# Attention program, GpSimd root-finding block: chain-link totals behind the completion waits

A Trainium2 kernel in raw Bass, reviewed for correctness before it was run.

## The reference

~~~python
import numpy as np
import jax
import jax.numpy as jnp
def _softmax(x, axis=-1):
    return jax.nn.softmax(x, axis=axis)
def _gelu(x):
    return jax.nn.gelu(x, approximate=True)
def _silu(x):
    return jax.nn.silu(x)
def _sigmoid(x):
    return jax.nn.sigmoid(x)
def _layernorm(x, axis=-1, eps=1e-05):
    m = jnp.mean(x, axis=axis, keepdims=True)
    v = jnp.var(x, axis=axis, keepdims=True)
    return (x - m) / jnp.sqrt(v + eps)
def _scatter_add(tgt, idx, src, axis=0):
    return tgt.at[idx].add(src)
def _segment_sum(src, seg, n):
    return jax.ops.segment_sum(src, seg, n)
kernel_name = 'mk_flamingo_gated_d1_seqx_r4_268260'
def setup_inputs(seed: int=0):
    np.random.seed(seed)
    _w = jnp.asarray
    def _rec_inputs():
        import jax
        import jax.numpy as jnp
        _rk = jax.random.key(seed)
        x = -0.0002928 + 1 * jax.random.normal(jax.random.fold_in(_rk, 1), (16, 512, 256), jnp.float32)
        _lenS = 512 - jax.random.randint(jax.random.fold_in(_rk, 7), (16,), 0, max(1, 512 // 4) + 1, jnp.int32)
        _lenS2 = 1601 - jax.random.randint(jax.random.fold_in(_rk, 8), (16,), 0, max(1, 1601 // 4) + 1, jnp.int32)
        _ctx_1024P = jax.random.normal(jax.random.fold_in(_rk, 11), (16, 16, 256), jnp.float32)
        _ctx_1024c = jax.random.dirichlet(jax.random.fold_in(_rk, 511), 0.3 * jnp.ones((16,), jnp.float32), (16, 1601))
        _ctx_1024t = jnp.einsum('bsk,bkd->bsd', _ctx_1024c, _ctx_1024P)
        _ctx_1024t = _ctx_1024t * jax.lax.rsqrt(jnp.mean(jnp.square(_ctx_1024t)) + 1e-12) * 0.953939
        ctx_1024 = -1.39393e-06 + 0.999914 * (_ctx_1024t + 0.3 * jax.random.normal(jax.random.fold_in(_rk, 611), (16, 1601, 256), jnp.float32))
        _g = jax.random.normal(jax.random.fold_in(_rk, 9001), (2, 1), jnp.float32)
        _g = jnp.sign(_g) * jnp.maximum(jnp.abs(_g), 1.0) + (_g == 0) * 1.0
        g_xattn = _g[0]
        g_ffn = _g[1]
        return (x, ctx_1024, g_xattn, g_ffn)
    x, ctx_1024, g_xattn, g_ffn = _rec_inputs()
    def _L0_xattn_setup():
        import jax, jax.numpy as jnp
        import numpy as np
        D_MODEL = 256
        N_HEADS = 16
        HEAD_DIM = D_MODEL // N_HEADS
        def sparsemax(x):
            x = x - jnp.max(x, axis=-1, keepdims=True)
            zs = -jnp.sort(-x, axis=-1)
            L = x.shape[-1]
            rho = jnp.arange(1, L + 1, dtype=x.dtype)
            cssv = jnp.cumsum(zs, axis=-1) - 1.0
            support = zs > cssv / rho
            k = jnp.maximum(jnp.sum(support, axis=-1, keepdims=True), 1)
            tau = jnp.take_along_axis(cssv, k - 1, axis=-1) / k.astype(x.dtype)
            return jnp.clip(x - tau, 0.0)
        def _split_heads(x):
            B, L, _ = x.shape
            return x.reshape(B, L, N_HEADS, HEAD_DIM).transpose(0, 2, 1, 3)
        key = jax.random.key(seed)
        ks = jax.random.split(key, 11)
        B, L = (2, 512)
        s = 0.02
        inp = {'q': jax.random.normal(ks[0], (B, L, D_MODEL), jnp.float32), 'k': jax.random.normal(ks[1], (B, L, D_MODEL), jnp.float32), 'v': jax.random.normal(ks[2], (B, L, D_MODEL), jnp.float32), 'Wq': jax.random.normal(ks[3], (D_MODEL, D_MODEL), jnp.float32) * s, 'bq': jnp.zeros((D_MODEL,), jnp.float32), 'Wk': jax.random.normal(ks[4], (D_MODEL, D_MODEL), jnp.float32) * s, 'bk': jnp.zeros((D_MODEL,), jnp.float32), 'Wv': jax.random.normal(ks[5], (D_MODEL, D_MODEL), jnp.float32) * s, 'bv': jnp.zeros((D_MODEL,), jnp.float32), 'Wo': jax.random.normal(ks[6], (D_MODEL, D_MODEL), jnp.float32) * s, 'bo': jnp.zeros((D_MODEL,), jnp.float32)}
        return inp
    _L0_xattn_all = _L0_xattn_setup()
    _L0_xattn_in = {k: v for k, v in _L0_xattn_all.items() if k in ('Wq', 'bq', 'Wk', 'bk', 'Wv', 'bv', 'Wo', 'bo')}
    del _L0_xattn_all
    def _L0_ffn_setup():
        import jax, jax.numpy as jnp
        import numpy as np
        D, H, E, K = (256, 256, 8, 2)
        def _moe(x, router_w, w_in, b_in, w_out, b_out):
            B, S, Dm = x.shape
            T = B * S
            x2 = x.reshape(T, Dm)
            logits = x2 @ router_w
            probs = jax.nn.softmax(logits, axis=-1)
            top_p, top_e = jax.lax.top_k(probs, K)
            flat_e = top_e.reshape(-1)
            flat_p = top_p.reshape(-1)
            tok = jnp.repeat(jnp.arange(T), K)
            order = jnp.argsort(flat_e)
            se, sp, st = (flat_e[order], flat_p[order], tok[order])
            xd = x2[st]
            N = xd.shape[0]
            h = jnp.zeros((N, H), x.dtype)
            for e in range(E):
                m = (se == e)[:, None]
                h = h + jnp.where(m, jax.nn.gelu(xd @ w_in[e] + b_in[e]), 0.0)
            y = jnp.zeros((N, Dm), x.dtype)
            for e in range(E):
                m = (se == e)[:, None]
                y = y + jnp.where(m, h @ w_out[e] + b_out[e], 0.0)
            y = y * sp[:, None]
            out = jnp.zeros((T, Dm), x.dtype).at[st].add(y)
            return out.reshape(B, S, Dm)
        key = jax.random.key(seed)
        ks = jax.random.split(key, 5)
        s = lambda k, shape, scale: jax.random.normal(k, shape, dtype=jnp.float32) * scale
        return {'input_batch': s(ks[0], (2, 128, D), 1.0), 'router_w': s(ks[1], (D, E), D ** (-0.5)), 'w_in': s(ks[2], (E, D, H), D ** (-0.5)), 'b_in': jnp.zeros((E, H), jnp.float32), 'w_out': s(ks[3], (E, H, D), H ** (-0.5)), 'b_out': jnp.zeros((E, D), jnp.float32)}
    _L0_ffn_all = _L0_ffn_setup()
    _L0_ffn_in = {k: v for k, v in _L0_ffn_all.items() if k in ('router_w', 'w_in', 'b_in', 'w_out', 'b_out')}
    del _L0_ffn_all
    return {'x': x, 'ctx_1024': ctx_1024, 'g_xattn': g_xattn, 'g_ffn': g_ffn, 'L0_xattn_Wq': _L0_xattn_in['Wq'], 'L0_xattn_bq': _L0_xattn_in['bq'], 'L0_xattn_Wk': _L0_xattn_in['Wk'], 'L0_xattn_bk': _L0_xattn_in['bk'], 'L0_xattn_Wv': _L0_xattn_in['Wv'], 'L0_xattn_bv': _L0_xattn_in['bv'], 'L0_xattn_Wo': _L0_xattn_in['Wo'], 'L0_xattn_bo': _L0_xattn_in['bo'], 'L0_ffn_router_w': _L0_ffn_in['router_w'], 'L0_ffn_w_in': _L0_ffn_in['w_in'], 'L0_ffn_b_in': _L0_ffn_in['b_in'], 'L0_ffn_w_out': _L0_ffn_in['w_out'], 'L0_ffn_b_out': _L0_ffn_in['b_out']}
def reference(x, ctx_1024, g_xattn, g_ffn, L0_xattn_Wq, L0_xattn_bq, L0_xattn_Wk, L0_xattn_bk, L0_xattn_Wv, L0_xattn_bv, L0_xattn_Wo, L0_xattn_bo, L0_ffn_router_w, L0_ffn_w_in, L0_ffn_b_in, L0_ffn_w_out, L0_ffn_b_out):
    import jax
    import jax.numpy as jnp
    def _L0_xattn_ref(q, k, v, Wq, bq, Wk, bk, Wv, bv, Wo, bo):
        import jax, jax.numpy as jnp
        import numpy as np
        D_MODEL = 256
        N_HEADS = 16
        HEAD_DIM = D_MODEL // N_HEADS
        def sparsemax(x):
            x = x - jnp.max(x, axis=-1, keepdims=True)
            zs = -jnp.sort(-x, axis=-1)
            L = x.shape[-1]
            rho = jnp.arange(1, L + 1, dtype=x.dtype)
            cssv = jnp.cumsum(zs, axis=-1) - 1.0
            support = zs > cssv / rho
            k = jnp.maximum(jnp.sum(support, axis=-1, keepdims=True), 1)
            tau = jnp.take_along_axis(cssv, k - 1, axis=-1) / k.astype(x.dtype)
            return jnp.clip(x - tau, 0.0)
        def _split_heads(x):
            B, L, _ = x.shape
            return x.reshape(B, L, N_HEADS, HEAD_DIM).transpose(0, 2, 1, 3)
        qh = _split_heads(q @ Wq + bq)
        kh = _split_heads(k @ Wk + bk)
        vh = _split_heads(v @ Wv + bv)
        scale = HEAD_DIM ** (-0.5)
        scores = jnp.einsum('bhqd,bhkd->bhqk', qh, kh) * scale
        attn = sparsemax(scores)
        out = jnp.einsum('bhqk,bhkd->bhqd', attn, vh)
        B, L = (q.shape[0], q.shape[1])
        out = out.transpose(0, 2, 1, 3).reshape(B, L, D_MODEL)
        return out @ Wo + bo
    def _L0_ffn_ref(input_batch, router_w, w_in, b_in, w_out, b_out):
        import jax, jax.numpy as jnp
        import numpy as np
        D, H, E, K = (256, 256, 8, 2)
        def _moe(x, router_w, w_in, b_in, w_out, b_out):
            B, S, Dm = x.shape
            T = B * S
            x2 = x.reshape(T, Dm)
            logits = x2 @ router_w
            probs = jax.nn.softmax(logits, axis=-1)
            top_p, top_e = jax.lax.top_k(probs, K)
            flat_e = top_e.reshape(-1)
            flat_p = top_p.reshape(-1)
            tok = jnp.repeat(jnp.arange(T), K)
            order = jnp.argsort(flat_e)
            se, sp, st = (flat_e[order], flat_p[order], tok[order])
            xd = x2[st]
            N = xd.shape[0]
            h = jnp.zeros((N, H), x.dtype)
            for e in range(E):
                m = (se == e)[:, None]
                h = h + jnp.where(m, jax.nn.gelu(xd @ w_in[e] + b_in[e]), 0.0)
            y = jnp.zeros((N, Dm), x.dtype)
            for e in range(E):
                m = (se == e)[:, None]
                y = y + jnp.where(m, h @ w_out[e] + b_out[e], 0.0)
            y = y * sp[:, None]
            out = jnp.zeros((T, Dm), x.dtype).at[st].add(y)
            return out.reshape(B, S, Dm)
        return _moe(input_batch, router_w, w_in, b_in, w_out, b_out)
    x = x + jnp.tanh(g_xattn[0]) * _L0_xattn_ref(_layernorm(x, axis=-1), ctx_1024, ctx_1024, L0_xattn_Wq, L0_xattn_bq, L0_xattn_Wk, L0_xattn_bk, L0_xattn_Wv, L0_xattn_bv, L0_xattn_Wo, L0_xattn_bo)
    x = x + jnp.tanh(g_ffn[0]) * _L0_ffn_ref(_layernorm(x, axis=-1), L0_ffn_router_w, L0_ffn_w_in, L0_ffn_b_in, L0_ffn_w_out, L0_ffn_b_out)
    return x
_drawn_inputs = setup_inputs
def setup_inputs(seed=0):
    import zlib
    import numpy as np
    out = dict(_drawn_inputs(seed))
    spreads = {'L0_xattn_bq': (0.0, 0.1),
     'L0_xattn_bk': (0.0, 0.8),
     'L0_xattn_bv': (0.0, 0.1),
     'L0_xattn_bo': (0.0, 0.1),
     'L0_ffn_b_in': (0.0, 0.291),
     'L0_ffn_b_out': (0.0, 0.1)}
    factors = {}
    for name, (base, spread) in spreads.items():
        noise = np.random.default_rng([zlib.crc32(name.encode()), seed]).standard_normal(out[name].shape)
        drawn = base * np.exp(spread * noise) if base else spread * noise
        out[name] = jnp.asarray(drawn.astype(out[name].dtype))
    for name, factor in factors.items():
        out[name] = (out[name] * factor).astype(out[name].dtype)
    return out
~~~

## The kernel before

This version failed with a data race:

~~~text
RaceCondition: Single-core race (core 0)
READ(a_over) without proper synchronization with prior op WRITE(a_over) which is Pool instruction #120, but this READ is only synchronized with Pool instructions through #119.
Prior Instruction I-9619 :  PL TensorScalarPtr out=[dt.float32@a_over_set:[[4, 128], [1, 4]]] in=[dt.float32@a_excess_set+28:[[32, 128], [1, 4]], -1] op0=AluOpType.add reverse0=False op1=AluOpType.bypass reverse1=False apply_transpose=False is_tensor_scalar_addr=False is_scalar_tensor_tensor=False is_tensor_tensor_scan=False negate_second_output=False  update:S[a_pool_chain]++1
Current Instruction I-9622 :  PL TensorTensor out=[dt.float32@a_far_off_set:[[4, 128], [1, 4]]] in=[dt.float32@a_over_set:[[4, 128], [1, 4]], dt.float32@a_over_set:[[4, 128], [1, 4]]] op=AluOpType.mult 
  Fi
~~~

Parts that the change does not touch are left out, as marked.

~~~python
from contextlib import ExitStack
import concourse.bass as bass
from concourse import mybir
F32 = mybir.dt.float32
BF16 = mybir.dt.bfloat16
I32 = mybir.dt.int32
U32 = mybir.dt.uint32
ALU = mybir.AluOpType
ACT = mybir.ActivationFunctionType
AX = mybir.AxisListType
P = 128
BATCH, QUERIES, KEYS, DIM = 16, 512, 1601, 256
HEADS, HEAD_DIM = 16, 16
EXPERTS, HIDDEN = 8, 256
SCALE = HEAD_DIM ** -0.5
EPS = 1e-5
HALVES = DIM // P
TILES = QUERIES // P
KCHUNKS = -(-KEYS // P)
LAST_KEYS = KEYS - (KCHUNKS - 1) * P
BANK = 512
KEY_PIECES = [(c, min(c + BANK, KEYS)) for c in range(0, KEYS, BANK)]
K_PARTS = [0, 1, 2, 0, 1, 0]
Q_PARTS = [0, 0, 0, 1, 1, 2]
GROUPS = len(K_PARTS)
SCORE_ROWS = GROUPS * HEAD_DIM
TAU_ROWS = 3
CHUNKS = 38
RUNS = [(KEYS * c // CHUNKS, KEYS * (c + 1) // CHUNKS) for c in range(CHUNKS)]
CAND = CHUNKS * 8
FIRST, SECOND = 2, 4
ROUNDS = 4
EXACT = 3e-5
BEFORE_LAST = 3e-4
GENERAL_STEPS = 26
def project_program(nc, x, ctx_t, wq, bq, wk, bk, wv, bv, ident_in, q_parts, k_parts, v_heads):
    with ExitStack() as ctx:
        def sb(name, shape, dt=F32):
            return ctx.enter_context(nc.sbuf_tensor("p_" + name, shape, dt))
        def sem(name):
            return ctx.enter_context(nc.semaphore("p_" + name))
        RING = 5
        ring = ctx.enter_context(nc.psum_tensor("p_ring", [P, RING, BANK], F32))
# ... lines 44 to 92 left out
        NJ = len(jobs)
# ... lines 94 to 227 left out
        def _(dve):
            dve.wait_ge(weights, 16 * 9)
            LINKS = 5 + 2
# ... lines 231 to 282 left out
def attend_program(nc, q_parts, k_parts, v_heads, ident_in, o_parts):
    N = BATCH * HEADS
    U = 6
    SLOTS = 3
    RING = 3
    LAG = 3
    S_PIECES = [(t, lo, min(lo + 2 * BANK, KEYS)) for t in range(TILES) for lo in range(0, KEYS, 2 * BANK)]
    T_PIECES = [range(c, min(c + 2, KCHUNKS)) for c in range(0, KCHUNKS, 2)]
    NS, NT = len(S_PIECES), len(T_PIECES)
# ... lines 292 to 320 left out
    with ExitStack() as ctx:
        def sb(name, shape, dt=F32):
            return ctx.enter_context(nc.sbuf_tensor("a_" + name, shape, dt))
        def sem(name):
            return ctx.enter_context(nc.semaphore("a_" + name))
        ring = ctx.enter_context(nc.psum_tensor("a_ring", [P, RING, 2 * BANK], F32))
        out_ps = ctx.enter_context(nc.psum_tensor("a_out", [P, BANK], F32))
        turn_ps = ctx.enter_context(nc.psum_tensor("a_turn", [P, BANK], F32))
# ... lines 329 to 394 left out
        SETUP = 5 + TILES
        LOADS = len(K_PARTS) + len(Q_PARTS) + 2
# ... lines 397 to 491 left out
            with pe.Fori(1, N // U) as g:
                for u in range(U):
                    step(g * U + u, u, g)
            for i in range(N // U * U, N + LAG + 1):
                step(i, i % U, i // U)
        @block.scalar
        def _(act):
            act.wait_ge(setup, SETUP)
            def measure_excess(i, u, r):
                if r == 0:
                    act.wait_ge(guessed, i + 1)
                else:
                    act.wait_ge(tau_tried, (ROUNDS - 1) * i + r)
                for t in range(TILES):
                    w, into = (SECOND, junk_act0) if r == 0 else (8, junk_act)
                    ins = nc.scalar.activation(into[:, t].rearrange("p (a b) -> p a b", a=CHUNKS), cand[:, u % SLOTS, t, :, 0:w], ACT.Relu,
                                               bias=ntau[:, u % 2, t:t + 1], accum_out=excess[:, u % 2, r, t:t + 1])
                ins.then_inc(excess_made, 1)
            def step(i, u):
                do_s, do_t = has(i, 0), has(i, LAG)
                ut = (u - LAG) % U
                if do_s and (not isinstance(i, int) or i >= SLOTS):
                    act.wait_ge(settled, i - SLOTS + 1)
                turn_at = ("s", 1) if do_s else ("t", 0)
                for g, own in enumerate(groups(do_s, do_t)):
                    for kind, n, place in own:
                        seq = before(i) + place
                        at = ring[:, slot(i, place)]
                        if (kind, n) == turn_at and do_t:
                            act.wait_ge(tau_turned, i - LAG + 1)
                            nc.scalar.copy(q_st[SCORE_ROWS:SCORE_ROWS + TAU_ROWS, ut], turn_ps[SCORE_ROWS:SCORE_ROWS + TAU_ROWS]).then_inc(tau_in_q, 1)
                        if kind == "t" and (not isinstance(i, int) or i > LAG):
                            act.wait_ge(products, NT * (i - LAG - 1) + n + 1)
                        act.wait_ge(piece_made, seq + 1)
                        if kind == "s":
                            t, lo, hi = S_PIECES[n]
                            nc.scalar.copy(scores[:, u % SLOTS, t, lo:hi], at[:, 0:hi - lo]).then_inc(piece_used, 1)
                        else:
                            rows = P if T_PIECES[n][-1] < KCHUNKS - 1 else LAST_KEYS
                            w = len(T_PIECES[n]) * BANK
                            nc.scalar.activation(attn[0:rows, n, 0:w], at[0:rows, 0:w], ACT.Relu).then_inc(piece_used, 1)
                    if g == 0 and has(i, LAG + 1):
                        o_slot = (u - LAG - 1) % 2
                        act.wait_ge(products, NT * (i - LAG))
                        if not isinstance(i, int) or i > LAG + 2:
                            act.wait_ge(out_stored[o_slot], 32 * (i - LAG - 1 - o_slot))
                        nc.scalar.copy(o_sb[:, o_slot], out_ps[:]).then_inc(out_copied, 1)
                    if g == 0 and has(i, 2):
                        measure_excess(i - 2, (u - 2) % U, ROUNDS - 1)
                    if g > 0 and has(i, 1):
                        measure_excess(i - 1, (u - 1) % U, g - 1)
            walk(act, step)
        @block.vector
        def _(dve):
            nc.vector.memset(k_st[SCORE_ROWS:SCORE_ROWS + TAU_ROWS], 1.0).then_inc(setup, 1)
            nc.vector.memset(ones[:], 1.0).then_inc(setup, 1)
            nc.vector.memset(zeros[:], 0.0).then_inc(setup, 1)
            for t in range(TILES):
                nc.vector.memset(weigh[:, t:t + 1], 2.0 ** t).then_inc(setup, 1)
            nc.vector.memset(out_ps[:], 0.0).then_inc(setup, 1)
            nc.vector.memset(flag[:], 0.0).then_inc(chain, 1)
            dve.wait_ge(ident_loaded, 16)
            nc.vector.tensor_copy(ident[:], ident_f[:]).then_inc(setup, 1)
            dve.wait_ge(setup, SETUP)
            dve.wait_ge(chain, 1)
            unsettled = dve.alloc_register("unsettled")
            bits = dve.alloc_register("bits")
            steps_left = dve.alloc_register("steps_left")
            V = nc.vector
            def view(tile, values, width, n):
                flat = tile[:, n * width:(n + 1) * width]
                return flat.rearrange("p (a b) -> p a b", a=CHUNKS) if len(values.shape) == 3 else flat
            def zeros_like(values):
                return (zeros[:].unsqueeze(2) if len(values.shape) == 3 else zeros[:]).broadcast_to(list(values.shape))
            def measure_own(t, values, width, nt):
                return V.scalar_tensor_tensor(out=view(junk, values, width, TILES + t), in0=values, scalar=nt[:, t:t + 1], in1=zeros_like(values), op0=ALU.add, op1=ALU.max,
                                              accum_out=own_excess[:, t:t + 1])
            def measure_count(t, values, width, nt, into):
                return V.scalar_tensor_tensor(out=view(junk, values, width, t), in0=values, scalar=nt[:, t:t + 1], in1=zeros_like(values), op0=ALU.add, op1=ALU.is_gt,
                                              accum_out=into)
            def start(i, u, link):
                c, nt = cand[:, u % SLOTS], ntau[:, u % 2]
                if not isinstance(i, int) or i >= 2:
                    dve.wait_ge(tau_split, i - 1)
                    dve.sem_inc(passed, 1)
                V.tensor_reduce(tops[:, u % 2].rearrange("p r t -> p t r"), c[:, :, :, 0:8:7].rearrange("p t c r -> p t r c"), AX.X, ALU.max, negate=True)
                yield from link(V.tensor_reduce(w1[:], c[:, :, :, 0], AX.X, ALU.add))
                yield from link(V.tensor_scalar(nt, w1[:], -1.0 / CHUNKS, None, ALU.mult))
                for t in range(TILES):
                    measure_own(t, c[:, t, :, 0:FIRST], CHUNKS * FIRST, nt)
                    ins = measure_count(t, c[:, t, :, 0:FIRST], CHUNKS * FIRST, nt, count[:, t:t + 1])
                yield from link(ins)
                e = own_excess[:]
                V.scalar_tensor_tensor(out=w2[:], in0=e, scalar=1.0, in1=e, op0=ALU.subtract, op1=ALU.mult)
                yield from link(V.tensor_scalar(w1[:], e, 1.0, None, ALU.add))
                yield from link(V.scalar_tensor_tensor(out=w1[:], in0=count[:], scalar=1.0, in1=w1[:], op0=ALU.max, op1=ALU.mult))
                yield from link(V.reciprocal(w1[:], w1[:]))
                yield from link(V.scalar_tensor_tensor(out=w3[:], in0=w2[:], scalar=-2.0, in1=w1[:], op0=ALU.mult, op1=ALU.mult))
                V.tensor_tensor(nt, nt, w3[:], ALU.add).then_inc(guessed, 1)
                yield
                dve.wait_ge(guessed, i + 1)
                for t in range(TILES):
                    ins = measure_count(t, c[:, t, :, 0:SECOND], CHUNKS * SECOND, nt, count4[:, t:t + 1])
                yield from link(ins)
                yield from link(V.tensor_scalar(count4[:], count4[:], 1.0, None, ALU.max))
                V.reciprocal(per_count[:, u % 2], count4[:]).then_inc(counted, 1)
            def slope(i, u, link):
                dve.wait_ge(fall_made, i + 1)
                yield from link(V.tensor_scalar(w1[:], fall[:], 1e-30, None, ALU.max))
                V.reciprocal(per_fall[:], w1[:]).then_inc(inv_made, 1)
            FIRST_LINKS, LAST_LINKS = 2 + 1 + 4 + 2 + 1, 2
            def links_before(i):
                if isinstance(i, int):
                    return 1 + FIRST_LINKS * min(max(0, i - 1), N) + LAST_LINKS * min(max(0, i - 2), N)
                return i * (FIRST_LINKS + LAST_LINKS) + (1 - FIRST_LINKS - 2 * LAST_LINKS)
            def general_path(sc, nt, lead):
                dve.sem_clear(general)
                links = [0]
                def link(ins):
                    links[0] += 1
                    ins.then_inc(general, 1)
                    dve.wait_ge(general, links[0])
                def mark(ins):
                    links[0] += 1
                    ins.then_inc(general, 1)
                every = zeros[:].broadcast_to([P, KEYS])
                mark(V.scalar_tensor_tensor(out=junk[:], in0=sc, scalar=nt, in1=every, op0=ALU.add, op1=ALU.max, accum_out=g_excess[:]))
                link(V.scalar_tensor_tensor(out=junk2[:], in0=sc, scalar=nt, in1=every, op0=ALU.add, op1=ALU.is_gt, accum_out=g_count[:]))
                link(V.tensor_scalar(g_count[:], g_count[:], 1.0, None, ALU.max))
                mark(V.reciprocal(g_count[:], g_count[:]))
                link(V.tensor_scalar(g_over1[:], g_excess[:], 1.0, None, ALU.subtract))
                mark(V.tensor_tensor(g_miss[:], g_over1[:], g_over1[:], ALU.mult))
                link(V.tensor_tensor(g_move[:], g_over1[:], g_count[:], ALU.mult))
                link(V.tensor_scalar(flag[:, 0:1], g_miss[:], EXACT ** 2, None, ALU.is_gt))
                link(V.tensor_tensor(nt, nt, g_move[:], ALU.subtract))
                mark(V.scalar_tensor_tensor(out=nt, in0=lead, scalar=1.0, in1=nt, op0=ALU.add, op1=ALU.min))
                link(V.transpose(flag_t[:], flag[:]))
                mark(V.scalar_tensor_tensor(out=nt, in0=lead, scalar=1.0 / KEYS, in1=nt, op0=ALU.add, op1=ALU.max))
                for q in range(P // 32):
                    ins = V.tensor_copy(flag_row[:, q], flag_t[32 * q:32 * q + 1])
                link(ins)
                with nc.allow_low_precision(reason="counts up to 128 are exact as integers"):
                    link(V.tensor_reduce(flag_i[:], flag_row[:], AX.XY, ALU.add))
                dve.reg_load(unsettled, flag_i[:])
                dve.reg_sub(steps_left, steps_left, 1)
                dve.reg_mul(unsettled, unsettled, steps_left)
            def settle(i, u, link):
                dve.wait_ge(bad_counted, i + 1)
                yield from link(V.scalar_tensor_tensor(out=tile_bits[:], in0=turn_ps[0:1, 0:TILES], scalar=1.0, in1=weigh[0:1], op0=ALU.min, op1=ALU.mult, accum_out=bit_sum[:]))
                yield from link(V.tensor_copy(bad_bits[:], bit_sum[:]))
                dve.sem_inc(passed, 1)
                yield
                yield
                dve.reg_load(bits, bad_bits[:])
                with dve.If(dve.snap(bits) > 0):
                    with dve.Fori(0, TILES) as t:
                        sc = scores[:, u % SLOTS, bass.ds(t, 1)].rearrange("p a b -> p (a b)")
                        nt, lead = ntau[:, u % 2, bass.ds(t, 1)], tops[:, u % 2, 0, bass.ds(t, 1)]
                        dve.reg_alu(unsettled, bits, 1, ALU.bitwise_and)
                        dve.reg_alu(bits, bits, 1, ALU.logical_shift_right)
                        dve.reg_mov(steps_left, GENERAL_STEPS + 1)
                        with dve.While(lambda: dve.snap(unsettled) > 0):
                            general_path(sc, nt, lead)
                dve.sem_inc(settled, 1)
            def step(i, u):
                made = [links_before(i)]
                def link(ins):
                    made[0] = made[0] + 1
                    ins.then_inc(chain, 1)
                    own = made[0]
                    yield
                    dve.wait_ge(chain, own)
                def beside(t):
                    last, prev = (u - 2) % U, (u - 1) % U
                    if t == 0 and has(i, 1):
                        dve.wait_ge(cand_made, i)
                        yield from start(i - 1, prev, link)
                    if t == 2 and has(i, 2):
                        yield from settle(i - 2, last, link)
                    if t == 3 and has(i, 1):
                        yield from slope(i - 1, prev, link)
                    dve.sem_inc(passed, 1)
                for t in range(TILES):
                    side = beside(t)
                    if has(i, 0):
                        dve.wait_ge(piece_used, before(i) + score_place(2 * t + 1, has(i, LAG)) + 1)
                        dve.sem_inc(passed, 1)
                        for c, (lo, hi) in enumerate(RUNS):
                            ins = V.max(cand[:, u % SLOTS, t, c], scores[:, u % SLOTS, t, lo:hi])
                            if c % 2:
                                next(side, None)
                        if t == TILES - 1:
                            ins.then_inc(cand_made, 1)
                    for _ in side:
                        pass
            walk(dve, step)
        @block.gpsimd
        def _(pool):
            pool.wait_ge(setup, SETUP)
            G = nc.gpsimd
            FIRST_LINKS, LAST_LINKS = 5 + 3 + 7, 4 + 3
            def links_before(i):
                if isinstance(i, int):
                    return FIRST_LINKS * min(max(0, i - 1), N) + LAST_LINKS * min(max(0, i - 2), N)
                return i * (FIRST_LINKS + LAST_LINKS) - FIRST_LINKS - 2 * LAST_LINKS
            def step(i, u):
                made = [links_before(i)]
                def link(ins):
                    made[0] = made[0] + 1
                    ins.then_inc(pool_chain, 1)
                    pool.wait_ge(pool_chain, made[0])
                    pool.sem_inc(passed_pool, 1)
                def last_step(i, u):
                    nt = ntau[:, u % 2]
                    pool.wait_ge(excess_made, ROUNDS * i + ROUNDS)
                    pool.sem_inc(passed_pool, 1)
                    link(G.tensor_scalar(over[:], excess[:, u % 2, ROUNDS - 1], -1.0, None, ALU.add))
                    G.tensor_tensor(far_off[:], over[:], over[:], ALU.mult)
                    link(G.tensor_tensor(move[:], over[:], inv[:], ALU.mult))
                    G.tensor_scalar(far_off[:], far_off[:], BEFORE_LAST ** 2, None, ALU.is_gt)
                    link(G.tensor_tensor(nt, nt, move[:], ALU.subtract))
                    link(G.tensor_tensor(cut_off[:], tops[:, u % 2, 1], nt, ALU.subtract))
                    link(G.tensor_scalar(cut_off[:], cut_off[:], 0.0, None, ALU.is_lt))
                    G.tensor_tensor(bad[:], cut_off[:], far_off[:], ALU.add).then_inc(bad_ready, 1)
                def second(i, u):
                    e, nt, ntop = excess[:, u % 2, 0], ntau[:, u % 2], tops[:, u % 2, 0]
                    pool.wait_ge(guessed, i + 1)
                    pool.sem_inc(passed_pool, 1)
                    G.tensor_tensor(depth[:], nt, ntop, ALU.subtract)
                    pool.wait_ge(counted, i + 1)
                    pool.sem_inc(passed_pool, 1)
                    pool.wait_ge(excess_made, ROUNDS * i + 1)
                    pool.sem_inc(passed_pool, 1)
                    link(G.tensor_scalar(over[:], e, 3.0, -1.0, ALU.min, ALU.add))
                    G.tensor_tensor(newton[:], over[:], per_count[:, u % 2], ALU.mult)
                    link(G.tensor_scalar(bend[:], over[:], -0.25, 0.5, ALU.mult, ALU.add))
                    G.tensor_tensor(depth[:], depth[:], newton[:], ALU.subtract)
                    link(G.tensor_tensor(bend[:], bend[:], over[:], ALU.mult))
                    link(G.tensor_tensor(bend[:], bend[:], newton[:], ALU.mult))
                    link(G.tensor_tensor(depth[:], depth[:], bend[:], ALU.subtract))
                    link(G.tensor_scalar(depth[:], depth[:], 1.0 / KEYS, 1.0, ALU.max, ALU.min))
                    G.tensor_tensor(nt, depth[:], ntop, ALU.add).then_inc(tau_tried, 1)
                def third(i, u):
                    e, nt = excess[:, u % 2], ntau[:, u % 2]
                    link(G.tensor_scalar(e_bound[:], e[:, 0], 0.25, 4.0, ALU.max, ALU.min))
                    G.tensor_tensor(model[:], e_bound[:], per_count[:, u % 2], ALU.mult)
                    pool.wait_ge(excess_made, ROUNDS * i + 2)
                    pool.sem_inc(passed_pool, 1)
                    link(G.tensor_scalar(over[:], e[:, 1], 1.5, -1.0, ALU.min, ALU.add))
                    G.tensor_scalar(bend[:], over[:], -0.5, 1.0, ALU.mult, ALU.add)
                    link(G.tensor_tensor(newton[:], over[:], model[:], ALU.mult))
                    link(G.tensor_tensor(move[:], newton[:], bend[:], ALU.mult))
                    G.tensor_tensor(nt, nt, move[:], ALU.subtract).then_inc(tau_tried, 1)
                    G.tensor_tensor(weight[:], move[:], model[:], ALU.mult)
                    G.tensor_tensor(square[:], move[:], move[:], ALU.mult)
                def slope(i, u):
                    e, nt = excess[:, u % 2], ntau[:, u % 2]
                    pool.wait_ge(excess_made, ROUNDS * i + 3)
                    pool.sem_inc(passed_pool, 1)
                    link(G.tensor_tensor(fall[:], e[:, 1], e[:, 2], ALU.subtract))
                    G.tensor_tensor(fall[:], fall[:], weight[:], ALU.mult).then_inc(fall_made, 1)
                    G.tensor_scalar(over[:], e[:, 2], -1.0, None, ALU.add)
                    pool.wait_ge(inv_made, i + 1)
                    pool.sem_inc(passed_pool, 1)
                    link(G.tensor_tensor(inv[:], square[:], per_fall[:], ALU.mult))
                    link(G.tensor_scalar(inv[:], inv[:], 0.5, 2.0, ALU.max, ALU.min))
                    link(G.tensor_tensor(inv[:], inv[:], model[:], ALU.mult))
                    link(G.tensor_tensor(move[:], over[:], inv[:], ALU.mult))
                    G.tensor_tensor(nt, nt, move[:], ALU.subtract).then_inc(tau_tried, 1)
                def divide_up(i, u):
                    nt = ntau[:, u % 2]
                    pool.wait_ge(settled, i + 1)
                    pool.sem_inc(passed_pool, 1)
                    pool.wait_ge(tau_turned, i)
                    pool.sem_inc(passed_pool, 1)
                    link(G.tensor_copy(split[:, :, 0], nt))
                    link(G.tensor_tensor(rest[:], nt, split[:, :, 0], ALU.subtract))
                    link(G.tensor_copy(split[:, :, 1], rest[:]))
                    G.tensor_tensor(split[:, :, 2], rest[:], split[:, :, 1], ALU.subtract).then_inc(tau_split, 1)
                if has(i, 2):
                    last_step(i - 2, (u - 2) % U)
                if has(i, 1):
                    second(i - 1, (u - 1) % U)
                    third(i - 1, (u - 1) % U)
                if has(i, 2):
                    divide_up(i - 2, (u - 2) % U)
                if has(i, 1):
                    slope(i - 1, (u - 1) % U)
            walk(pool, step)
def experts_program(nc, x, g_attn, g_ffn, wo, bo, o_parts, router_w, w_in, b_in, w_out, b_out, ident_in, out):
    with ExitStack() as ctx:
        def sb(name, shape, dt=F32):
            return ctx.enter_context(nc.sbuf_tensor("e_" + name, shape, dt))
        def sem(name):
            return ctx.enter_context(nc.semaphore("e_" + name))
        def ps(name, banks):
            return ctx.enter_context(nc.psum_tensor("e_" + name, [P, banks, BANK], F32))
        hid_ps = ps("hid_ps", 4)
        y_ps = ps("y_ps", 2)
        turn_ps = ps("turn_ps", 2)
        p_tile = [turn_ps[:, t // 2, (t % 2) * DIM:(t % 2 + 1) * DIM] for t in range(TILES)]
        y_tile = [y_ps[:, t // 2, (t % 2) * DIM:(t % 2 + 1) * DIM] for t in range(TILES)]
        win_s = sb("w_in", [P, EXPERTS, HALVES, HIDDEN])
        wout_s = sb("w_out", [P, EXPERTS, HALVES, DIM])
        bin_s = sb("b_in", [P, EXPERTS, HALVES])
        bout_s = sb("b_out", [EXPERTS, DIM])
        wo_s = sb("wo", [P, HALVES, DIM])
        wr_s = sb("router", [P, HALVES, EXPERTS])
        bo_s = sb("bo", [P, DIM])
        ident = sb("ident", [P, P])
        g_s = sb("g", [P, 2])
        gates = sb("gates", [P, 2])
        places = sb("places", [P, EXPERTS])
        places_i = sb("places_i", [P, EXPERTS], I32)
        x_s = sb("x", [P, TILES, DIM])
        o_s = sb("o", [P, HALVES, 4, QUERIES])
        osum = sb("osum", [P, HALVES, QUERIES])
        x2_s = sb("x2", [P, 2, TILES, DIM])
        stats = sb("stats", [P, TILES, 6])
        moments = sb("moments", [P, TILES, 2])
        veps, std, rstd, fix = (sb(n, [P, TILES]) for n in ("veps", "std", "rstd", "fix"))
        xn = sb("xn", [P, TILES, DIM])
        xnt_s = sb("xnt", [P, 2, HALVES, QUERIES])
        logits = sb("logits", [P, TILES, EXPERTS])
        best = sb("best", [P, TILES, 8])
        best_i = sb("best_i", [P, TILES, 8], U32)
        best_f = sb("best_f", [P, TILES, 8])
        nbest = sb("nbest", [P, TILES])
        prob = sb("prob", [P, TILES, EXPERTS])
        mass = sb("mass", [P, TILES])
        rmass = sb("rmass", [P, TILES])
        pick = sb("pick", [P, TILES, EXPERTS])
        pick2 = sb("pick2", [P, TILES, EXPERTS])
        gate_s = sb("gate", [P, 2, TILES, EXPERTS])
        gate_t = sb("gate_t", [EXPERTS, QUERIES])
        hid = sb("hid", [P, 2, HALVES, QUERIES])
        acc = sb("acc", [P, TILES, DIM])
        res = sb("res", [P, TILES, DIM])
        weights, x_loaded, o_loaded, stored = sem("weights"), sem("x_loaded"), sem("o_loaded"), sem("stored")
        g_tanh = sem("g_tanh")
        places_made = sem("places_made")
        consts = sem("consts")
        chain = sem("chain")
        o_summed = sem("o_summed")
        projected = sem("projected")
        x2_done = sem("x2_done")
        stats_done = sem("stats_done")
        std_done = sem("std_done")
        normed = sem("normed")
        turned = sem("turned")
        xnt_done = sem("xnt_done")
        routed = sem("routed")
        best_done = sem("best_done")
        exp_done = sem("exp_done")
        gate_done = sem("gate_done")
        gate_turned = sem("gate_turned")
        gate_t_done = sem("gate_t_done")
        bias_made = sem("bias_made")
        hid_made = sem("hid_made")
        hid_done = sem("hid_done")
        y_made = sem("y_made")
        passed = sem("passed")
        y_used = sem("y_used")
        finished = sem("finished")
        LOADS = 9 + EXPERTS * HALVES
        block = ctx.enter_context(nc.Block())
        @block.sync
        def _(sp):
            sp.dma_start(win_s[:], w_in.rearrange("e (a p) n -> p e a n", p=P)).then_inc(weights, 16)
            sp.dma_start(wout_s[:], w_out.rearrange("e (a p) n -> p e a n", p=P)).then_inc(weights, 16)
            for e in range(EXPERTS):
                for a in range(HALVES):
                    sp.dma_start(bin_s[:, e, a:a + 1], b_in[e, a * P:(a + 1) * P].rearrange("(p o) -> p o", o=1)).then_inc(weights, 16)
            sp.dma_start(bout_s[:], b_out).then_inc(weights, 16)
            sp.dma_start(wo_s[:], wo.rearrange("(a p) n -> p a n", p=P)).then_inc(weights, 16)
            sp.dma_start(wr_s[:], router_w.rearrange("(a p) n -> p a n", p=P)).then_inc(weights, 16)
            sp.dma_start(bo_s[:], bo.rearrange("(o n) -> o n", o=1).broadcast_to([P, DIM])).then_inc(weights, 16)
            sp.dma_start(ident[:], ident_in).then_inc(weights, 16)
            for n, g in enumerate((g_attn, g_ffn)):
                sp.dma_start(g_s[:, n:n + 1], g.rearrange("(o n) -> o n", o=1).broadcast_to([P, 1])).then_inc(weights, 16)
            with sp.Fori(0, BATCH) as b:
                sp.wait_ge(x2_done, TILES * b)
                sp.dma_start(x_s[:], x[b].rearrange("(t p) d -> p t d", p=P)).then_inc(x_loaded, 16)
                for s in range(4):
                    sp.dma_start(o_s[:, :, s], o_parts[s, bass.ds(b * DIM, DIM)].rearrange("(a p) n -> p a n", p=P)).then_inc(o_loaded, 16)
        @block.gpsimd
        def _(pool):
            nc.gpsimd.iota(places_i[:], pattern=[[1, EXPERTS]], base=0, channel_multiplier=0).then_inc(places_made, 1)
            with pool.Fori(0, BATCH) as b:
                pool.wait_ge(finished, TILES * (b + 1))
                pool.dma_start(out[b].rearrange("(t p) d -> p t d", p=P), res[:]).then_inc(stored, 16)
            pool.wait_ge(stored, 16 * BATCH)
        def walk(engine, prepare, experts, stages):
            def batch(b, u, last=False):
                experts(b, u, (lambda k: None) if last else (lambda k: prepare(b + 1, 1 - u, k)))
            for k in range(stages):
                prepare(0, 0, k)
            with engine.Fori(0, (BATCH - 1) // 2) as g:
                for u in range(2):
                    batch(2 * g + u, u)
            for b in range((BATCH - 1) // 2 * 2, BATCH):
# ... lines 893 to 972 left out
        def _(dve):
            V = nc.vector
# ... lines 975 to 980 left out
            STAGE_LINKS = [2 + 1, 2, 5, 0, 1 + 2 + 4, 2]
# ... lines 982 to 1065 left out
def program(nc, x, ctx_t, ident, g_xattn, g_ffn, wq, bq, wk, bk, wv, bv, wo, bo, router_w, w_in, b_in, w_out, b_out, out):
    q_parts = nc.dram_tensor("q_parts", (3, BATCH * DIM, QUERIES), BF16).ap()
    k_parts = nc.dram_tensor("k_parts", (3, BATCH * DIM, KEYS), BF16).ap()
    v_heads = nc.dram_tensor("v_heads", (BATCH * HEADS, P, KCHUNKS, HEAD_DIM), F32).ap()
    o_parts = nc.dram_tensor("o_parts", (4, BATCH * DIM, QUERIES), F32).ap()
# ... lines 1071 to 1073 left out
_INS = ["x", "ctx_t", "ident", "g_xattn", "g_ffn", "L0_xattn_Wq", "L0_xattn_bq", "L0_xattn_Wk", "L0_xattn_bk",
        "L0_xattn_Wv", "L0_xattn_bv", "L0_xattn_Wo", "L0_xattn_bo", "L0_ffn_router_w", "L0_ffn_w_in", "L0_ffn_b_in",
        "L0_ffn_w_out", "L0_ffn_b_out"]
def kernel(**inputs):
# ... lines 1078 to 1085 left out
    for name in _INS:
        a = np.ascontiguousarray(laid[name])
        arrays[f"in_{name}"] = a
        args.append(nc.dram_tensor(f"in_{name}", a.shape, mybir.dt.from_np(a.dtype), kind="ExternalInput").ap())
    out = nc.dram_tensor("out_0", (BATCH, QUERIES, DIM), F32, kind="ExternalOutput").ap()
# ... lines 1091 to 1094 left out
~~~

## The change

The GpSimd block refines each head's sparsemax threshold and orders its own dependent instructions through a running count on `pool_chain`. Each step computes its starting count in closed form, so the same code serves the unrolled steps and the rolled loop. The change restates how many links each stage contributes per head, so that every `link` waits for its own instruction's increment. This is meant to remove the reported race on `a_over`.

~~~diff
--- before.py
+++ after.py
@@ -688,9 +688,9 @@
         @block.gpsimd
         def _(pool):
             pool.wait_ge(setup, SETUP)
             G = nc.gpsimd
-            FIRST_LINKS, LAST_LINKS = 5 + 3 + 7, 4 + 3
+            FIRST_LINKS, LAST_LINKS = 6 + 4 + 5, 5 + 3
             def links_before(i):
                 if isinstance(i, int):
                     return FIRST_LINKS * min(max(0, i - 1), N) + LAST_LINKS * min(max(0, i - 2), N)
                 return i * (FIRST_LINKS + LAST_LINKS) - FIRST_LINKS - 2 * LAST_LINKS
~~~

## The check

The check is the build for the chip, then a run in the instruction-level simulator with its race detector on. The run must end, and the outputs must be finite and agree with the reference within bounds. The ways it can end:

A. it passes
B. a data race: two accesses to the same memory (SBUF, PSUM or DRAM) that nothing orders, a PSUM bank conflict among them
C. a semaphore race: a wait that different increments can meet, or an increment or clear that is not ordered with a wait and can change what the wait sees
D. deadlock or hang: instructions wait on each other for ever, whether the build finds the cycle, the simulator stops, or the run times out
E. NaN or inf turns up in an output or on the way
F. wrong values: finite, but they differ from the reference by more than the check allows
G. a read of memory that was never written or still holds another tile's data, or an access out of bounds
H. the build refuses the kernel: no space, an operand or instruction that the hardware rules do not allow, or a check of the builder such as low-precision accumulation
I. the chip stops the program with an error

## The review, before the run

**Link counts (highest risk).** `link` waits for `made[0]`, which is seeded by `links_before(i)`. A total that is too low lets waits pass early; one that is too high hangs.
- `second` links `over`, `bend`, `bend*over`, `bend*newton`, `depth-bend` and the clip: 6.
- `third` links `e_bound`, `over`, `newton`, `move`: 4.
- `slope` links `fall`, then `inv` three times, then `move`: 5.
- `last_step` links `over`, `move`, `nt`, and `cut_off` twice: 5.
- `divide_up` links 3.

So FIRST is 15 and LAST is 8, as the new line says. The old FIRST was also 15, but the old LAST was 7. Before step 3 the true count is 15 + 23 = 38, while the old formula gave 37. The first wait of step 3 was therefore already met, which matches the report: `far_off` read `over` one Pool instruction too early. The Trainium skill's "GPSIMD Engine Reference" says consecutive Pool instructions are not a barrier between cores, so the wait is needed.

**Static against rolled form.** At i=6 the integer form gives 15·5 + 8·4 = 107, and the loop form gives 23·6 − 15 − 16 = 107. At i=252 they give 15·251 + 8·250 = 5765 and 23·252 − 31 = 5765. At i=257, `min(..., N)` gives 256 FIRST and 255 LAST, which matches the tail.

**Unlinked Pool instructions.** A wait on a later link covers every earlier Pool instruction.
- `far_off` square to compare: `link(move)` lies between.
- `newton` to `depth`: `link(bend)` lies between.
- `model` to `newton`: `link(over)` lies between.
- `weight` and `square` into `slope`: `link(fall)` completes before either is read.
- `over` in `slope`: the first `inv` link precedes its read.
- The unlinked `nt` write ending `slope`: the next `last_step` waits for `excess_made` 4i+4, which ACT signals only after `tau_tried` 3i+3.
- Reuse of `move`, `bend`, `inv`, `over`: every earlier reader is followed by a completed link or by that handshake.

**Cross-engine counts.** ACT runs rounds 0, 1, 2 for head i−1 and round 3 for head i−2 first in its step, so `excess_made` rises in order 4i+1..4i+4, as Pool expects. `tau_tried` gets three increments per head, against ACT's `(ROUNDS - 1) * i + r`.

**Reused buffers.** `ntau`, `tops`, `excess` and `per_count` have two slots, and DVE's `wait_ge(tau_split, i - 1)` holds reuse until `divide_up(i-2)`. `bad` is rewritten only after `settled`, which follows the PE count. `split` waits on `tau_turned`. `fall` and `per_fall` are ordered by `fall_made` and `inv_made`.

**DVE chain.** `start` links 9 and `slope` 1, giving the declared 10; `settle` links 2. The extra 1 is the `flag` memset. DVE's `w1` is reused after an unlinked reciprocal, but `wait_ge(cand_made, i)` rests on a later DVE instruction and so covers it.

**Deadlock.** Pool's `divide_up(i-2)` needs `settled`, which DVE produces at t=2 of step i. DVE's `slope` at t=3 needs `fall_made`, which Pool makes after `divide_up`. No cycle appears in the visible code.

**Numerics and shapes.** The change touches no operand. `fall` is floored at 1e-30, `inv` is clipped to [0.5, 2] before scaling, and `depth` is clipped. Rows with error above `BEFORE_LAST`, or with a possibly truncated candidate list, go to `general_path`. Its mark/link order is sound, and `sem_clear(general)` follows a completed wait.

**Least trust.** The earlier run stopped at Pool step 3, so the tau transpose through `turn_ps`, the later steady state and all of `experts_program` had not been exercised in it. The PE code and the experts' `STAGE_LINKS` stages are left out and cannot be recounted. A similar miscount there would be a race or a hang.

Chances: A 81%, B 7%, C 2%, D 3%, E 1%, F 4%, G 1%, H 1%, I 0%.

Forecast: A.

## The result

The version passed the check. It also gave the right result on a Trainium2 chip.

## Why

**What the edit changes.** FIRST_LINKS is 15 before and after (`5 + 3 + 7`, then `6 + 4 + 5`). Only LAST_LINKS moves, from 7 to 8. The first version raced and this one passed, so the change in that one number accounts for the different result.

**The count.** `last_step` links `over`, `move`, `nt` and `cut_off` twice, which is 5. `divide_up` links both `split` copies and `rest`, which is 3. Each link adds one to `pool_chain` and waits through `pool.wait_ge(pool_chain, made[0])`, where `made` starts at `links_before(i)`.

Pool has made 15 links by the end of step 1 and 15 + 23 = 38 by the end of step 2. The old formula seeded step 3 with 15·2 + 7·1 = 37. Its first link raised `made[0]` to 38, a value already reached, so `far_off` was free to read `over` unordered. The new seed is 38, so the wait asks for 39, which only that instruction's own increment supplies.

**The match with the report.** The racing writer reads `a_excess_set+28`. With 32 elements per partition, 28 is slot 1 (16) plus round 3 (12), so this is `last_step` of an odd head. Head 1 is the earliest, and step 3 handles it. Head 0 was safe because the old seed for step 2 was a correct 15.

**The rolled form.** The loop expression is now 23i − 31 and equals the integer form at i = 6 (107) and i = 252 (5765). The old one was 22i − 29, short by i − 2. From i = 25 the shortfall is 23 or more, so every link wait of a step would have been met in advance (not run).

**The opposite slip.** With LAST_LINKS at 9, step 3 would start at 39 and wait for 40, while only 39 increments could have arrived. Pool would wait for ever (not run).

**Instructions that are not linked.** `weight` and `square` are read in `slope` only after `link(G.tensor_tensor(fall[:], e[:, 1], e[:, 2], ALU.subtract))`. The last `nt` write of `slope` reaches `last_step` through `tau_tried`, then ACT, then `pool.wait_ge(excess_made, ROUNDS * i + ROUNDS)`. The `far_off` square reaches its compare through the link on `move`. The `far_off` ordering relies on the same total being exact; the one through `tau_tried` does not use `pool_chain`.

**Slot reuse.** `ntau`, `tops`, `excess` and `per_count` have two slots. DVE's `dve.wait_ge(tau_split, i - 1)` comes before it refills a slot of `ntau`, `tops` or `per_count`. ACT refills `excess`, and it first waits for `guessed`, which DVE raises after that wait.

**Not settled.** The PE code and most of the experts program are left out. The pass shows that they ran clean, but not by which lines.

## On a chip

A simulator pass does not show that the chip's own arithmetic stays within the bounds. Here the chip run gave the right result. Whether the old count would have given wrong numbers on a chip was not run, and nothing shown decides it.

## The review in hindsight

The forecast was right. The deciding step was the recount of every `link` call by stage, ending in 15 and 8, followed by "the true count is 15 + 23 = 38, while the old formula gave 37", which ties the failed run to the edited number. Comparing the rolled and integer forms at i = 6 and i = 252 closed the steady state.

Two statements went too far. From the Trainium skill's "GPSIMD Engine Reference" the review concluded that "the wait is needed". That page's hazard is a read of partitions that a different core wrote. Here `over` and `far_off` cover the same 128 partitions, so each core reads its own share. The need for the wait rests on the race report, not on that page.

The review also said that the tau transpose had not been exercised in the earlier run. `divide_up` for head 0 belongs to Pool step 2, before the reported step 3, so that transpose may already have run. Neither point affects the forecast.

## What to carry to other kernels

Where waits use a running count with a closed-form start, recount the increments stage by stage from the code and compare the total at the first step where each stage has contributed. A total one too low lets the first wait of a later step pass on an old increment, as the race report showed. Check the rolled formula against the integer one at both ends of the loop. When only a constant changes, find which term's sum moved, since a regrouping with the same sum does nothing.
